# Macaron block: top-1 expert FFN, diagonal state-space scan, top-1 expert FFN

A Trainium2 kernel in raw Bass, and a series of changes to it. Each change is traced through the code, then its result is given.

The kernel routes 4096 tokens to eight experts, runs the expert feed-forward on 39 sorted tiles of 128 rows, passes the result through a state-space scan in eight chunks of 512 tokens, and then routes and runs the experts a second time. In each expert phase Pool gathers and scatters rows, the scalar engine normalises and applies Gelu, the scalar and vector engines split operands into high and low fp16 parts, and the tensor engine transposes and multiplies. In the scan the tensor engine forms state inputs in `bank[2]` and outputs in `ybanks` (banks 4 to 7), while the vector engine runs the recurrence and adds the outputs to the residual in `xs`. Engines are ordered only by counted semaphores, and `idle` issues matmuls whose results nobody reads.

## The inputs

The reference program's inputs, by name, type and shape:

~~~text
L0_attn_u: float32 [1, 4096, 256]
L0_attn_A_real: float32 [128]
L0_attn_A_imag: float32 [128]
L0_attn_B: float32 [128, 256]
L0_attn_C: float32 [256, 128]
L0_ffn_Wr: float32 [256, 8]
L0_ffn_W1: float32 [8, 256, 1024]
L0_ffn_b1: float32 [8, 1024]
L0_ffn_W2: float32 [8, 1024, 256]
L0_ffn_b2: float32 [8, 256]
~~~

## The kernel

This version passes the check below. Parts that the changes do not touch are left out, as marked.

~~~python
import math
from contextlib import ExitStack
import concourse.bass as bass
from concourse import mybir
F32 = mybir.dt.float32
F16 = mybir.dt.float16
BF16 = mybir.dt.bfloat16
I32 = mybir.dt.int32
U32 = mybir.dt.uint32
U8 = mybir.dt.uint8
ALU = mybir.AluOpType
ACT = mybir.ActivationFunctionType
AX = mybir.AxisListType.X
ABSMAX = bass.bass_isa.ReduceOp.absmax
P = 128
T = 4096
D = 256
DC = D // P
E = 8
F = 1024
FC = F // P
N = 128
NJ = T // P
CH = 512
CT = CH // P
NC = T // CH
NT = NJ + E - 1
NTE = NT + NT % 2
PAIRS = 2
RW = D + 2
NB = E + 1
GR = 8
RING = 6
EPS = 1e-5
DT = 0.01
BIG = 8192.0
SX = 2.0 ** 10
TOP = 2.0 ** 14
HB = float(D)
EXPONENT = 0x7F800000
TINY = 1e-30
WE = DC * F
WB = 2 * WE * 2
LAG = 4
NW = 2 * E
class Chain:
    def __init__(self, engine, sem):
        self.engine, self.sem, self.n = engine, sem, 0
    def link(self, instruction):
        instruction.then_inc(self.sem, 1)
        self.n += 1
        self.engine.wait_ge(self.sem, self.n)
def macaron(nc, A):
    u, out = A["L0_attn_u"][0], A["out"][0]
    x1_dram = nc.dram_tensor("x_after_ffn1", [T, RW], F32, kind="Internal").ap()
    rec_dram = {ph: nc.dram_tensor(f"records_{ph}", [T, 4], F32, kind="Internal").ap() for ph in (1, 2)}
    x2_dram = nc.dram_tensor("x_after_ssm", [T, D], F32, kind="Internal").ap()
    ctx = ExitStack()
    with ctx:
        def sb(name, shape, dt=F32):
            return ctx.enter_context(nc.sbuf_tensor(name, shape, dt))
        def sem(name):
            return ctx.enter_context(nc.semaphore(name))
        ARENA = 15872
# ... lines 65 to 105 left out
        eid = sb("eid", [P, NT], I32)
        def view(at, *shape, dt=F32):
            size = 1
            for s in shape:
                size *= s
            words = size // 2 if dt in (F16, BF16) else size
            assert at + words <= ARENA
            a = big[:, 2 * E * WB + 4 * at:2 * E * WB + 4 * (at + words)].bitcast(dt)
            names = "abcd"[:len(shape)]
            if len(shape) == 1:
                return a
            return a.rearrange("p (" + " ".join(names) + ") -> p " + " ".join(names),
                               **{n: s for n, s in zip(names, shape)})
# ... lines 119 to 138 left out
        xng = [view(9728 + k * D, D) for k in range(2)]
        xts = [view(10240 + k * 256, 2, DC, P, dt=F16) for k in range(2)]
        xs = view(0, NJ, RW)
        uns = [view(NJ * RW + k * CT * D, CT, D) for k in range(2)]
        uts = [view(NJ * RW + 2 * CT * D + k * DC * CH, DC, CH) for k in range(2)]
        zz = view(NJ * RW + 2 * CT * D + 2 * DC * CH, 2, CH)
        zb = view(NJ * RW + 2 * CT * D + 2 * DC * CH + 2 * CH, 2, CH)
        hr = [view(NJ * RW + 2 * CT * D + 2 * DC * CH + 4 * CH + k * CH, CH) for k in range(2)]
        aa = view(11264, 2, CH)
        spare = sb("spare", [P, 1])
        ln2 = sb("ln2", [P, 1])
        recf = sb("recf", [P, RING, 4])
        stats = sb("stats", [P, 2, 6])
        var1 = sb("var1", [P, NJ])
        rs = sb("rs", [P, NJ])
        nb = sb("nb", [P, NJ])
        sd = sb("sd", [P, NJ])
        lpart = sb("lpart", [P, CT, E])
        junk = sb("junk", [P, D], BF16)
        banks = ctx.enter_context(nc.psum_tensor("banks", [P, 8 * 512], F32))
        bank = [banks[:, 512 * k:512 * (k + 1)] for k in range(8)]
        dumps = [iota_i[:].bitcast(BF16), junk[:], bank[3][:, 0:D], bank[3][:, D:2 * D]]
        ybanks = banks[:, 4 * 512:8 * 512].rearrange("p (i w) -> p i w", i=CT)
        par_in = sem("par_in")
        xload = [sem(f"xload{c}") for c in range(NC)]
        wload = [sem(f"wload{t}") for t in range(NW)]
        iota_done = sem("iota_done")
        const_done = sem("const_done")
        par_t = sem("par_t")
        par_sb = sem("par_sb")
        dve_chain = sem("dve_chain")
        pool_chain = sem("pool_chain")
        rho_in = sem("rho_in")
# ... lines 172 to 189 left out
        S = {}
# ... lines 191 to 205 left out
        def in_slot(k):
            return len(range(k, NT, RING))
        def weight_parts(e, which):
            a = big[:, (2 * e + which) * WB:(2 * e + which + 1) * WB].bitcast(F16)
            if which == 0:
                a = a.rearrange("p (h w) -> p h w", h=2)
            else:
                a = a.rearrange("p (f h d) -> p h f d", f=FC, h=2)
            return a[:, 0], a[:, 1]
        def raw(e, which):
            a = big[:, (2 * e + which + LAG) * WB:(2 * e + which + LAG + 1) * WB].bitcast(F32)
            return a if which == 0 else a.rearrange("p (f d) -> p f d", f=FC)
# ... lines 218 to 221 left out
        NPAR = 6
        BATCHES = ((0, 1), (1, 3), (3, 5), (5, NC))
        block = ctx.enter_context(nc.Block())
        @block.sync
        def _(sp):
            def load_x(c):
                sp.dma_start(xall[:, c], u_chunks[c]).then_inc(xload[c], 16)
# ... lines 229 to 256 left out
            def store_records(ph):
                sp.wait_ge(S[ph]["rec_ready"], 1)
                sp.dma_start(rec_dram[ph].rearrange("(p j) k -> p j k", p=P), records[:]).then_inc(S[ph]["rec_stored"], 16)
# ... lines 260 to 263 left out
            for c in range(NC):
                sp.dma_start(xs[:, c * CT:(c + 1) * CT, :], x1_chunks[c]).then_inc(s_load[c], 16)
            for c in range(NC):
                sp.wait_ge(s_x2, c + 1)
                sp.dma_start(x2_chunks[c], xs[:, c * CT:(c + 1) * CT, 0:D]).then_inc(s_stored[2 * c // NC], 16)
                if c == NC - 2:
                    load_b2(2)
# ... lines 271 to 274 left out
        def _(pool):
            chain = Chain(pool, pool_chain)
            pool.iota(iota_i[:], [[1, P]], base=0, channel_multiplier=0).then_inc(iota_done, 1)
            pool.iota(part_i[:], [[0, 1]], base=0, channel_multiplier=1).then_inc(iota_done, 1)
            pool.memset(mhalf[:], -0.5).then_inc(iota_done, 1)
# ... lines 280 to 285 left out
            pool.tensor_tensor(shift, xneg, rstd, ALU.mult).then_inc(a_nb, 1)
            def ffn(ph, src, dst):
                s = S[ph]
                table = src
                pool.wait_ge(s["sorted_sb"], 1)
                if ph == 2:
                    for k in range(2):
                        pool.wait_ge(s_stored[k], 16 * (NC // 2))
                def fetch(q):
                    k = q % RING
                    if q >= RING:
                        pool.wait_ge(s["o"], q - RING + 1)
                    for to, source, index in ((xg[k], table, 0), (recf[:, k, :], rec_dram[ph], 1)):
                        if index == 1 and q == 0:
                            pool.wait_ge(s["sorted_all"], 1)
                            pool.wait_ge(s["rec_stored"], 16)
                        pool.indirect_dma_start(to, None, source, bass.IndirectOffsetOnAxis(
                            ap=sorti[:, q, index:index + 1].bitcast(U32), axis=0)).then_inc(s["gath"][k], 16)
                def scatter(q):
                    pool.wait_ge(s["o"], q + 1)
                    pool.indirect_dma_start(dst, bass.IndirectOffsetOnAxis(ap=sorti[:, q, 2:3].bitcast(U32), axis=0),
                                            og[q % 2] if ph == 1 else og[q % 2][:, 0:D], None, bounds_check=T - 1, oob_is_err=False) \
                        .then_inc(s["scat"][q % RING], 16)
                for q in range(RING):
                    fetch(q)
                for q in range(NT):
                    scatter(q)
                    if q + RING < NT:
                        fetch(q + RING)
# ... lines 315 to 325 left out
            def second_norm(of):
                chain.link(pool.tensor_scalar(m2[:, of], m2[:, of], 1.0 / D, EPS, ALU.mult, ALU.add))
                chain.link(pool.tensor_tensor(rstd[:, of], m2[:, of], mhalf[:, of], ALU.pow))
                pool.tensor_tensor(shift[:, of], nmean[:, of], rstd[:, of], ALU.mult).then_inc(s_nb2, 1)
# ... lines 330 to 350 left out
        def _(act):
            def turned_x(c):
                act.wait_ge(a_t, c + 1)
                if c >= 2:
                    act.wait_ge(a_lg, c - 1)
                for d in range(DC):
                    last = act.copy(xt[c % 2][:, d, :], bank[2 * (c % 2) + d][:])
                last.then_inc(a_xt, 1)
            def row_sums(e, which):
                act.wait_ge(wload[2 * e + which], 16)
                src = raw(e, which)
                to = dump if which == 0 else dump.rearrange("p (f d) -> p f d", f=FC)
                n = 2 * e + which
                if n:
                    act.wait_ge(w_sum, n)
                act.activation(to, src, ACT.Abs, accum_out=wsum[:, n:n + 1]).then_inc(w_sum, 1)
            def high_part(e, which):
                hi, lo = weight_parts(e, which)
                n = 2 * e + which
                act.wait_ge(w_sc, e + 1)
                if e >= 2:
                    act.wait_ge(w_lo, n - LAG + 1)
                act.activation(hi, raw(e, which), ACT.Copy, scale=wscale[:, n:n + 1]).then_inc(w_hi, 1)
            def odds(ph):
                act.wait_ge(S[ph]["diff"], 1)
                act.activation(rt[1], rt[0], ACT.Exp, bias=ln2[:, 0:1]).then_inc(S[ph]["exps"], 1)
            turned_x(0)
            turned_x(1)
# ... lines 379 to 396 left out
                if e + 1 < E:
                    row_sums(e + 1, 0)
                    row_sums(e + 1, 1)
                high_part(e, 1)
                if e == 3:
                    odds(1)
            def ffn(ph):
                s = S[ph]
                act.activation(spare[:], mhalf[:, 0:1], ACT.Gelu)
                act.wait_ge(owners, ph)
                act.wait_ge(inv_done, 1)
                def norm(q):
                    if q >= 2:
                        act.wait_ge(s["turned"], q - 1)
                    act.wait_ge(s["gath"][q % RING], q // RING * 32 + 32)
                    act.activation(xng[q % 2], xg[q % RING], ACT.Identity, bias=recf[:, q % RING, 0:1],
                                   scale=recf[:, q % RING, 1:2]).then_inc(s["xn"], 1)
                experts = {}
                def high_x(q):
                    e = experts[q] = act.value_load(eid[0:1, q:q + 1], min_val=0, max_val=E - 1)
                    act.wait_ge(s["turned"], q + 1)
                    if q >= 2:
                        act.wait_ge(s["xt"], q - 1)
                        act.wait_ge(s["m1"], q * 2 - 2)
                    src = bank[6 + q % 2][:, 0:DC * P].rearrange("p (c t) -> p c t", c=DC)
                    act.activation(xts[q % 2][:, 0], src, ACT.Copy, scale=xscale[:, bass.ds(e, 1)]).then_inc(s["xt_hi"], 1)
                norm(0)
                high_x(0)
                norm(1)
                high_x(1)
                norm(2)
                for q in range(NT):
                    e = experts[q]
                    for half in range(2):
                        act.wait_ge(s["m1"], q * 2 + half + 1)
                        if half == 0 and q >= 2:
                            act.wait_ge(s["hsplit"], q * 2 - 2)
                        for f in range(half * 4, half * 4 + 4):
                            src = bank[2 * (q % 2) + half][:, (f % 4) * P:(f % 4 + 1) * P]
                            last = act.activation(hb[q % 2][:, f, :], src, ACT.Gelu,
                                                  bias=b1t[:, bass.ds(e * FC + f, 1)], scale=inv1[:, bass.ds(e, 1)])
                        last.then_inc(s["gelu"], 1)
                    if q + 2 < NT:
                        high_x(q + 2)
                    if q + 3 < NT:
                        norm(q + 3)
            ffn(1)
            act.activation(spare[:], mhalf[:, 0:1], ACT.Exp)
            def normalise(c):
                act.wait_ge(s_nb, 1 + 2 * sum(first <= c for first, last in BATCHES[1:]))
                if c >= 2:
                    act.wait_ge(s_ut, c - 1)
                for i in range(CT):
                    j = c * CT + i
                    act.activation(uns[c % 2][:, i, :], xs[:, j, 0:D], ACT.Identity, bias=nb[:, j:j + 1],
                                   scale=rs[:, j:j + 1]).then_inc(s_un, 1)
            def turned(c):
                act.wait_ge(s_ut, c + 1)
                if c >= 2:
                    act.wait_ge(s_lx, c - 1)
                for d in range(DC):
                    last = act.copy(uts[c % 2][:, d, :], bank[d])
                last.then_inc(s_uts, 1)
            def squares(c):
                act.wait_ge(s_x2, c + 1)
                act.wait_ge(s_nm, c + 1)
                if c >= 1:
                    act.wait_ge(s_sq, c)
                for i in range(CT):
                    j = c * CT + i
                    last = act.activation(dumps[i], xs[:, j, 0:D], ACT.Square, bias=nmean[:, j:j + 1],
                                          accum_out=m2[:, j:j + 1])
                last.then_inc(s_sq, 1)
            normalise(0)
# ... lines 471 to 485 left out
        def _(dve):
# ... lines 487 to 490 left out
            link(dve.tensor_copy(part[:], part_i[:]))
            dve.tensor_scalar(ident[:], iota_r[:], part[:], None, ALU.is_equal).then_inc(const_done, 1)
            dve.tensor_scalar(onesf, iota_r[:], part[:], -1.0, ALU.is_lt, ALU.mult)
            link(dve.tensor_scalar(gbc, iota_r[:], part[:], BIG, ALU.is_equal, ALU.mult))
# ... lines 495 to 523 left out
            def low_part(e, which):
                hi, lo = weight_parts(e, which)
                n = 2 * e + which
                dve.wait_ge(w_hi, n + 1)
                dve.scalar_tensor_tensor(lo, raw(e, which), wscale[:, n:n + 1], hi, ALU.mult, ALU.subtract) \
                    .then_inc(w_lo, 1)
# ... lines 530 to 537 left out
            dve.tensor_copy(bt[:], bank[4][:, 0:DC * N].rearrange("p (c n) -> p c n", c=DC))
            dve.tensor_copy(ct[:, 0:D], bank[4][:, DC * N:DC * N + D]).then_inc(par_sb, 1)
            entry_stats(1)
            dve.wait_ge(ext_t, 1)
# ... lines 542 to 571 left out
            def readout(part):
                col_a, col_b, how = (0, 1, ALU.subtract) if part == 0 else (1, 0, ALU.add)
                tmp = aa[:, part, :]
                link(dve.tensor_scalar(tmp, turn[:, col_b, :], col(15), None, ALU.mult))
                link(dve.scalar_tensor_tensor(back[:, part, :], turn[:, col_a, :], col(14), tmp, ALU.mult, how))
            def bounds_up():
                dve.wait_ge(g_t, 1)
                link(dve.tensor_reduce(gtop[0:NW + E, :], bank[7][0:NW + E, 0:P], AX, ALU.max))
                dve.tensor_scalar(gbc[0:NW + E, :], onesf[0:NW + E, :], gtop[0:NW + E, :], None, ALU.mult) \
                    .then_inc(g_max, 1)
            def product_scales():
# ... lines 583 to 592 left out
                link(dve.reciprocal(hpow[:], hpow[:]))
                dve.tensor_tensor(hscale[:], hscale[:], hpow[:], ALU.mult).then_inc(inv_done, 1)
            je = lambda a: a.rearrange("p (j e) -> p j e", e=E)
            ej = lambda a: a.rearrange("p (e j) -> p e j", e=E)
# ... lines 597 to 599 left out
            first = rt[5][:, NJ:2 * NJ]
            pos = rt[5][:, 2 * NJ:3 * NJ]
            tile = rt[5][:, 3 * NJ:4 * NJ]
            small = lambda k: rt[5][:, 5 * NJ + 8 * k:5 * NJ + 8 * k + 8]
            cnt, tiles, tend, base = small(0), small(1), small(2), small(3)
            onehot = rt[3][:, 0:E * NJ // 2].bitcast(BF16)
            def route_choose(ph):
                s = S[ph]
                link(dve.tensor_reduce(top, logits[:], AX, ALU.max))
                link(dve.tensor_tensor(je(rt[2]), logits[:], over_e(top), ALU.is_equal))
                link(dve.tensor_tensor(je(rt[2]), je(rt[2]), rev[:].unsqueeze(1).to_broadcast([P, NJ, E]), ALU.mult))
                link(dve.tensor_reduce(first, je(rt[2]), AX, ALU.max))
                dve.tensor_tensor(je(onehot), rev[:].unsqueeze(1).to_broadcast([P, NJ, E]), over_e(first),
                                  ALU.is_equal).then_inc(s["onehot"], 1)
                dve.tensor_tensor(je(rt[0]), logits[:], over_e(top), ALU.subtract).then_inc(s["top"], 1)
            def route_odds(ph):
                s = S[ph]
                dve.wait_ge(s["top"], 1)
                dve.wait_ge(a_nb if ph == 1 else s_nb2, ph)
                dve.tensor_tensor(je(rt[0]), je(rt[0]), over_e(rstd), ALU.mult).then_inc(s["diff"], 1)
            def route_count(ph):
                s = S[ph]
                dve.wait_ge(s["counts"], 1)
                total, before = (ej(bank[0][:, 256 * k:256 * k + 256]) for k in (1, 0))
                link(dve.tensor_reduce(cnt, total, AX, ALU.add))
                link(dve.tensor_scalar(tiles.bitcast(I32), cnt, float(P - 1), None, ALU.add))
                link(dve.tensor_scalar(tend.bitcast(I32), tiles.bitcast(I32), 7, None, ALU.arith_shift_right))
                link(dve.scalar_tensor_tensor(base, tend.bitcast(I32), float(P), cnt, ALU.mult, ALU.subtract))
                link(dve.tensor_tensor(total[:, 1:E, 0], total[:, 1:E, 0], base[:, 0:E - 1], ALU.add))
                link(dve.tensor_tensor_scan(rt[4], one[:].to_broadcast([P, E * NJ]), bank[0][:, 256:512], -1.0,
                                            ALU.mult, ALU.add))
                link(dve.tensor_tensor(rt[2], rt[4], bank[0][:, 0:256], ALU.add))
                with nc.allow_low_precision(reason="whole numbers under 2 ** 24, exact as int32"):
                    link(dve.tensor_reduce(tile.bitcast(I32), swap(rt[2]), AX, ALU.max))
            def route_tiles(ph):
                posi = tile.bitcast(I32)
                dve.tensor_scalar(place_i[:, 0], posi, P - 1, None, ALU.bitwise_and)
                link(dve.tensor_scalar(place_i[:, 1], posi, 7, None, ALU.arith_shift_right))
                link(dve.tensor_copy(place_h, place_i.unsqueeze(3).to_broadcast([P, 2, NJ, PAIRS])))
                pairs = lambda a: a.rearrange("p j (k t) -> p j k t", t=PAIRS)
                link(dve.tensor_tensor(
                    pairs(q1), iota_h[:, int(BIG) // P:int(BIG) // P + NTE].rearrange("p (k t) -> p k t", t=PAIRS).unsqueeze(1)
                    .to_broadcast([P, NJ, NTE // PAIRS, PAIRS]),
                    place_h[:, 1].unsqueeze(2).to_broadcast([P, NJ, NTE // PAIRS, PAIRS]), ALU.is_equal))
                dve.tensor_tensor(pairs(sval), pairs(q1),
                                  token_h[:].unsqueeze(2).to_broadcast([P, NJ, NTE // PAIRS, PAIRS]), ALU.mult) \
                    .then_inc(S[ph]["vals"], 1)
            def route_rows(ph, g):
                of = slice(GR * g, GR * g + GR)
                dve.tensor_tensor(
                    onerow[:, of, :].rearrange("p j (k t) -> p j k t", t=PAIRS),
                    iota_h[:].rearrange("p (k t) -> p k t", t=PAIRS).unsqueeze(1).to_broadcast([P, GR, P // PAIRS, PAIRS]),
                    place_h[:, 0, of, :].unsqueeze(2).to_broadcast([P, GR, P // PAIRS, PAIRS]), ALU.is_equal) \
                    .then_inc(S[ph]["row"], 1)
            def route_owners(ph):
                ntc = view(12288, NT, E)
                link(dve.tensor_copy(tiles, tend.bitcast(I32)))
                link(dve.tensor_tensor_scan(tend, one[:].to_broadcast([P, E]), tiles, 0.0, ALU.mult, ALU.add))
                link(dve.tensor_tensor(ntc, iota_r[:, 0:NT].unsqueeze(2).to_broadcast([P, NT, E]),
                                       tend.unsqueeze(1).to_broadcast([P, NT, E]), ALU.is_ge))
                eidf = view(12800, NT)
                link(dve.tensor_reduce(eidf, ntc, AX, ALU.add))
                dve.tensor_scalar(eid[:], eidf, float(E - 1), None, ALU.min).then_inc(owners, 1)
            def route_weigh(ph):
                s = S[ph]
                dve.wait_ge(s["exps"], 1)
                link(dve.tensor_reduce(halfp, je(rt[1]), AX, ALU.add))
                dve.reciprocal(halfp, halfp).then_inc(s["rec_ready"], 1)
            def route_sorted(ph):
                s = S[ph]
                dve.wait_ge(s["rowused"], NJ // GR)
                number = bank[1][:, 0:NT]
                upper, empty, token, high = (view(12928 + NTE * k, NT) for k in range(4))
                dve.tensor_scalar(empty, number, 0.0, BIG, ALU.is_equal, ALU.mult)
                link(dve.tensor_scalar(upper, number, 0.0, None, ALU.is_gt))
                link(dve.tensor_tensor(token, number, upper, ALU.subtract))
                link(dve.scalar_tensor_tensor(token, token, float(T // 2), empty, ALU.add, ALU.add))
                dve.tensor_scalar(sorti[:, :, 0], token, float(T - 1), None, ALU.min).then_inc(s["sorted_sb"], 1)
                dve.wait_ge(s["sorted_sb"], 1)
                dve.tensor_scalar(sorti[:, :, 1], sorti[:, :, 0], P - 1, 5, ALU.bitwise_and, ALU.arith_shift_left)
                dve.tensor_copy(sorti[:, :, 2], token)
                link(dve.tensor_scalar(high.bitcast(I32), sorti[:, :, 0], 7, None, ALU.arith_shift_right))
                dve.tensor_tensor(sorti[:, :, 1], sorti[:, :, 1], high.bitcast(I32), ALU.add).then_inc(s["sorted_all"], 1)
            def ffn(ph):
                s = S[ph]
                dve.wait_ge(owners, ph)
                experts = {}
                def split_x(q):
                    e = experts[q] = dve.value_load(eid[0:1, q:q + 1], min_val=0, max_val=E - 1)
                    src = bank[6 + q % 2][:, 0:DC * P].rearrange("p (c t) -> p c t", c=DC)
                    sc = xscale[:, bass.ds(e, 1)]
                    dve.wait_ge(s["xt_hi"], q + 1)
                    dve.scalar_tensor_tensor(xts[q % 2][:, 1], src, sc, xts[q % 2][:, 0], ALU.mult, ALU.subtract) \
                        .then_inc(s["xt"], 1)
                def split_h(q):
                    sc = hscale[:, bass.ds(experts[q], 1)]
                    if q >= 2:
                        dve.wait_ge(s["m2"], q - 1)
                    for half in range(2):
                        f = slice(4 * half, 4 * half + 4)
                        dve.wait_ge(s["gelu"], q * 2 + half + 1)
                        dve.tensor_scalar(hs[q % 2][:, 0, f, :], hb[q % 2][:, f, :], sc, None, ALU.mult) \
                            .then_inc(s["h_hi"], 1)
                        dve.wait_ge(s["h_hi"], q * 2 + half + 1)
                        dve.scalar_tensor_tensor(hs[q % 2][:, 1, f, :], hb[q % 2][:, f, :], sc,
                                                 hs[q % 2][:, 0, f, :], ALU.mult, ALU.subtract).then_inc(s["hsplit"], 1)
                def result(q):
                    e = experts[q]
                    if q == 0:
                        dve.wait_ge(s["b2in"], 16)
                    dve.wait_ge(s["m2"], q + 1)
                    if q >= 2:
                        dve.wait_ge(s["scat"][(q - 2) % RING], (q - 2) // RING * 16 + 16)
                    o, acc = og[q % 2][:, 0:D], bank[4 + q % 2]
                    i2 = inv2[:, bass.ds(e, 1)]
                    dve.scalar_tensor_tensor(o, acc[:, 0:D], i2, b2b[:, bass.ds(e * D, D)], ALU.mult, ALU.add) \
                        .then_inc(s["o_chain"], 1)
                    dve.wait_ge(s["o_chain"], q + 1)
                    last = dve.scalar_tensor_tensor(o, o, recf[:, q % RING, 2:3], xg[q % RING], ALU.mult, ALU.add)
                    if ph == 1:
                        link(last)
                        link(dve.bn_stats(stats[:, q % 2, :], o))
                        last = dve.bn_aggr(og[q % 2][:, D:D + 2], stats[:, q % 2, :])
                    last.then_inc(s["o"], 1)
                split_x(0)
                split_x(1)
                split_h(0)
                for q in range(NT):
                    if q + 2 < NT:
                        split_x(q + 2)
                    if q + 1 < NT:
                        split_h(q + 1)
                    result(q)
                    if ph == 1:
                        if 8 <= q < 17:
                            double(1 << (q - 8))
                        if q == 18:
                            link(dve.memset(state[:], 0.0))
                        if q in (20, 22):
                            readout((q - 20) // 2)
# ... lines 740 to 785 left out
            ffn(1)
            both = lambda a: a.unsqueeze(1).to_broadcast([P, 2, CH])
            def logits_of(c):
                of = slice(c * CT, (c + 1) * CT)
                if c + 1 < NC:
                    dve.wait_ge(s_y, c + 1)
                    scores, from_x, mean = ybanks[:, :, D:D + E], ybanks[:, :, D + NB:D + NB + E], ybanks[:, :, D + E]
                else:
                    dve.wait_ge(s_ext, 1)
                    ext, from_x = (bank[2][:, 64 * k:64 * k + 4 * w].rearrange("p (i e) -> p i e", e=w)
                                   for k, w in ((0, NB), (1, E)))
                    scores, mean = ext[:, :, 0:E], ext[:, :, E]
                dve.scalar_tensor_tensor(nmean[:, of], mean, -1.0, xs[:, of, D], ALU.mult, ALU.subtract).then_inc(s_nm, 1)
                dve.wait_ge(s_nb, 2 * sum(first <= c for first, last in BATCHES))
                link(dve.tensor_tensor(lpart[:], from_x, sd[:, of].unsqueeze(2).to_broadcast([P, CT, E]), ALU.mult))
                dve.tensor_tensor(logits[:, of, :], lpart[:], scores, ALU.add).then_inc(s_lg, 1)
            def add_y(c):
                dve.wait_ge(s_y, c + 1)
                rows = xs[:, c * CT:(c + 1) * CT, 0:D]
                dve.tensor_tensor(rows, rows, ybanks[:, :, 0:D], ALU.add).then_inc(s_x2, 1)
            for begin, end in BATCHES:
                for c in range(begin, end):
                    dve.wait_ge(s_load[c], 16)
                of = slice(begin * CT, end * CT)
                dve.tensor_scalar(nb[:, of], xs[:, of, D], -1.0, None, ALU.mult).then_inc(s_neg, 1)
            for c in range(NC):
                dve.wait_ge(s_g, c + 1)
                if c >= 1:
                    dve.wait_ge(s_state, c)
                dve.tensor_tensor(zz, turn[:], both(bank[2]), ALU.mult).then_inc(s_mod, 1)
                dve.wait_ge(s_mod, c + 1)
                for part_of in range(2):
                    scan = dve.tensor_tensor_scan(zz[:, part_of, :], rho[:].to_broadcast([P, CH]), zz[:, part_of, :],
                                                  state[:, part_of:part_of + 1], ALU.mult, ALU.add)
                scan.then_inc(s_scan, 1)
                if c >= 1:
                    logits_of(c - 1)
                    add_y(c - 1)
                dve.wait_ge(s_scan, c + 1)
                link(dve.tensor_tensor(zb, zz, back[:], ALU.mult))
                if c >= 2:
                    dve.wait_ge(s_y, c - 1)
                dve.tensor_tensor(hr[c % 2], zb[:, 0, :], zb[:, 1, :], ALU.add).then_inc(s_hr, 1)
            logits_of(NC - 1)
            dve.wait_ge(s_lg, NC)
            route_choose(2)
            add_y(NC - 1)
            route_count(2)
            route_odds(2)
            route_tiles(2)
            for g in range(NJ // GR):
                route_rows(2, g)
            route_weigh(2)
            route_sorted(2)
            route_owners(2)
            ffn(2)
        @block.tensor
        def _(pe):
            pe.wait_ge(const_done, 2)
            pe.wait_ge(par_in, 16 * NPAR)
            for c in range(DC):
                pe.transpose(bank[4][:, c * N:(c + 1) * N], braw[:, c * P:(c + 1) * P], ident[:])
                pe.transpose(bank[4][:, DC * N + c * P:DC * N + (c + 1) * P], craw[:, c, :], ident[:])
            pe.transpose(bank[5][:, 0:E * FC], b1raw, ident[0:E * FC, 0:E * FC])
            for c in range(DC):
                last = pe.matmul(bank[5][:, E * FC:E * FC + E], onesf, wr[:, c, :], start=(c == 0), stop=(c == DC - 1))
            last.then_inc(par_t, 1)
            def turn_rows(src, to, done):
                for d in range(DC):
                    for i in range(CT):
                        last = pe.transpose(to[d][:, i * P:(i + 1) * P], src[:, i, d * P:(d + 1) * P], ident[:])
                last.then_inc(done, 1)
            def idle(times, to, width=P):
                for _ in range(times):
                    pe.matmul(to[:, 0:width], ident[:], turn[:, 0, 0:width], start=True, stop=True)
            def entry_turn(c):
                pe.wait_ge(xload[c], 16)
                if c >= 2:
                    pe.wait_ge(a_xt, c - 1)
                turn_rows(xall[:, c], bank[2 * (c % 2):2 * (c % 2) + 2], a_t)
            entry_turn(0)
            for c in range(NC):
                if c + 1 < NC:
                    entry_turn(c + 1)
                if c == 0:
                    pe.wait_ge(par_sb, DC)
                    for d in range(DC):
                        last = pe.matmul(bank[7][:, 0:NB], craw[:, d, :], wrc[:, d, :], start=(d == 0), stop=(d == DC - 1))
                    last.then_inc(ext_t, 1)
                pe.wait_ge(a_xt, c + 1)
                for i in range(CT):
                    at = (c * CT + i) * E
                    for d in range(DC):
                        last = pe.matmul(bank[6][:, at:at + E], xt[c % 2][:, d, i * P:(i + 1) * P], wrc[:, d, 0:E],
                                         start=(d == 0), stop=(d == DC - 1))
                last.then_inc(a_lg, 1)
            def largest_bounds():
                pe.wait_ge(g_in, 1)
                pe.transpose(bank[7][0:NW + E, 0:P], bound[:], ident[:]).then_inc(g_t, 1)
                pe.wait_ge(g_max, 1)
                pe.matmul(bank[7][:, 256:256 + NW + E], gbc[0:NW + E, :], ident[0:NW + E, 0:NW + E], start=True,
                          stop=True).then_inc(g_all, 1)
            def route(ph):
                s = S[ph]
                onehot = rt[3][:, 0:E * NJ // 2].bitcast(BF16)
                pe.wait_ge(s["onehot"], 1)
                if ph == 1:
                    pe.wait_ge(par_sb, 1 + DC)
                by_expert = onehot.rearrange("p (j e) -> p e j", e=E)
                counted = [bank[0][:, 256 * k:256 * k + 256].rearrange("p (e j) -> p e j", e=E) for k in range(2)]
                pe.matmul(counted[0], earlier[:], by_expert, start=True, stop=True)
                pe.matmul(counted[1], ones[:], by_expert, start=True, stop=True).then_inc(s["counts"], 1)
                if ph == 2:
                    idle(24, bank[2])
                pe.wait_ge(s["vals"], 1)
                for g in range(NJ // GR):
                    pe.wait_ge(s["row"], g + 1)
                    for j in range(GR * g, GR * g + GR):
                        last = pe.matmul(bank[1][:, 0:NTE], onerow[:, j, :], sval[:, j, :], start=(j == 0), stop=(j == NJ - 1))
                    last.then_inc(s["rowused"], 1)
                if ph == 2:
                    idle(24, bank[2])
                pe.wait_ge(owners, ph)
            def ffn(ph):
                s = S[ph]
                def turn_tile(q):
                    pe.wait_ge(s["xn"], q + 1)
                    if q >= 2:
                        pe.wait_ge(s["xt"], q - 1)
                    for d in range(DC):
                        last = pe.transpose(bank[6 + q % 2][:, d * P:(d + 1) * P], xng[q % 2][:, d * P:(d + 1) * P],
                                            ident[:])
                    last.then_inc(s["turned"], 1)
                def weights_of(q):
                    return pe.snap(pe.value_load(eid[0:1, q:q + 1], min_val=0, max_val=E - 1) * (2 * WB))
                def product1(q, w):
                    pe.wait_ge(s["xt"], q + 1)
                    for half in range(2):
                        acc = bank[2 * (q % 2) + half]
                        if q >= 2:
                            pe.wait_ge(s["gelu"], q * 2 - 3 + half)
                        blocks = [[big[:, bass.ds(w + 2 * (wpart * WE + d * F + f * P), 2 * P)].bitcast(F16)
                                   for wpart in range(2) for d in range(DC)] for f in range(4 * half, 4 * half + 4)]
                        for block_of in blocks[0] + blocks[1] + blocks[2] + blocks[3]:
                            pe.lower_ap(block_of, for_matmul_weights=True)
                        for f, weights in enumerate(blocks):
                            n = 0
                            for wpart in range(2):
                                for d in range(DC):
                                    for xpart in range(2 - wpart):
                                        last = pe.matmul(acc[:, f * P:(f + 1) * P], weights[wpart * DC + d],
                                                         xts[q % 2][:, xpart, d, :], start=(n == 0), stop=(n == 5))
                                        n += 1
                        last.then_inc(s["m1"], 1)
                def product2(q, w):
# ... lines 941 to 943 left out
                    for half in range(2):
                        pe.wait_ge(s["hsplit"], q * 2 + half + 1)
                        fs = range(4 * half, 4 * half + 4)
                        parts = [[big[:, bass.ds(w + (WB + (2 * f + h) * 2 * D), 2 * D)].bitcast(F16) for h in range(2)] for f in fs]
                        for block_of in parts[0] + parts[1] + parts[2] + parts[3]:
                            pe.lower_ap(block_of)
                        for f, (high, low) in zip(fs, parts):
                            pe.matmul(acc, hs[q % 2][:, 0, f, :], high, start=(f == 0), stop=False)
                            pe.matmul(acc, hs[q % 2][:, 0, f, :], low, start=False, stop=False)
                            last = pe.matmul(acc, hs[q % 2][:, 1, f, :], high, start=False, stop=(f == FC - 1))
                    last.then_inc(s["m2"], 1)
                turn_tile(0)
                turn_tile(1)
                w = weights_of(0)
                if ph == 1:
                    pe.wait_ge(w_lo, NW)
                product1(0, w)
                for q in range(NT):
                    if q + 1 < NT:
                        w_next = weights_of(q + 1)
                    if q + 2 < NT:
                        turn_tile(q + 2)
                    if q + 1 < NT:
                        product1(q + 1, w_next)
                    product2(q, w)
                    w = w_next
            route(1)
            largest_bounds()
            ffn(1)
            def turn_chunk(c):
                if c >= 1:
                    pe.wait_ge(s_uts, c)
                for i in range(CT):
                    pe.wait_ge(s_un, c * CT + i + 1)
                    for d in range(DC):
                        last = pe.transpose(bank[d][:, i * P:(i + 1) * P], uns[c % 2][:, i, d * P:(d + 1) * P], ident[:])
                last.then_inc(s_ut, 1)
            def into_states(c):
                pe.wait_ge(s_uts, c + 1)
                if c >= 1:
                    pe.wait_ge(s_mod, c)
                for d in range(DC):
                    last = pe.matmul(bank[2], bt[:, d, :], uts[c % 2][:, d, :], start=(d == 0), stop=(d == DC - 1))
                last.then_inc(s_g, 1)
            def out_of_states(c):
                last_one = c + 1 == NC
                if last_one:
                    pe.wait_ge(s_mod, NC)
                if c >= 1:
                    pe.wait_ge(s_lg, c)
                    pe.wait_ge(s_x2, c)
                for i in range(CT):
                    to = bank[2][:, 64 + i * E:64 + (i + 1) * E] if last_one else ybanks[:, i, D + NB:D + NB + E]
                    for d in range(DC):
                        last = pe.matmul(to, uts[c % 2][:, d, i * P:(i + 1) * P], wrc[:, d, 0:E],
                                         start=(d == 0), stop=(d == DC - 1))
                last.then_inc(s_lx, 1)
                if c + 2 >= NC:
                    idle(8 if c + 2 == NC else 16, bank[0])
                pe.wait_ge(s_hr, c + 1)
                if last_one:
                    for i in range(CT):
                        last = pe.matmul(bank[2][:, i * NB:(i + 1) * NB], hr[c % 2][:, i * P:(i + 1) * P], ct[:, D:D + NB],
                                         start=True, stop=True)
                    last.then_inc(s_ext, 1)
                width = D if last_one else D + NB
                for i in range(CT):
                    last = pe.matmul(ybanks[:, i, 0:width], hr[c % 2][:, i * P:(i + 1) * P], ct[:, 0:width], start=True,
                                     stop=True)
                last.then_inc(s_y, 1)
            idle(12, bank[2], CH)
            turn_chunk(0)
            into_states(0)
            turn_chunk(1)
            for c in range(NC):
                if c + 1 < NC:
                    into_states(c + 1)
                if c + 2 < NC:
# ... lines 1022 to 1025 left out
INPUTS = ("L0_attn_u L0_attn_A_real L0_attn_A_imag L0_attn_B L0_attn_C L0_ffn_Wr L0_ffn_W1 L0_ffn_b1 L0_ffn_W2 "
          "L0_ffn_b2").split()
def kernel(**inputs):
    import concourse.bacc as bacc
    import numpy as np
    from concourse.bass_utils import run_bass_kernel_spmd
    nc = bacc.Bacc("TRN2", target_bir_lowering=False, num_devices=1)
    arrays = {name: np.ascontiguousarray(inputs[name]) for name in INPUTS}
    aps = {name: nc.dram_tensor(name, a.shape, F32, kind="ExternalInput").ap() for name, a in arrays.items()}
    aps["out"] = nc.dram_tensor("out", (1, T, D), F32, kind="ExternalOutput").ap()
    macaron(nc, aps)
    return run_bass_kernel_spmd(nc, [arrays], core_ids=[0]).results[0]["out"]
~~~

## The check

Each version is built for the chip and then run in the instruction-level simulator with its race detector on. The run must end, and the outputs must be finite and agree with the reference within bounds. A version can fail by a data race (a PSUM bank conflict among them), a semaphore race, a deadlock, NaN or inf, wrong values, a read of memory that it has not written, or a refusal by the build. The simulator fills memory that was never written with NaN and refuses most reads of bytes that still belong to an earlier tile.

## Change 1, to the kernel above

~~~diff
--- before.py
+++ after.py
@@ -857,7 +857,7 @@
                 last.then_inc(done, 1)
             def idle(times, to, width=P):
                 for _ in range(times):
-                    pe.matmul(to[:, 0:width], ident[:], turn[:, 0, 0:width], start=True, stop=True)
+                    pe.matmul(to[:, 0:width], ident[:], iota_r[:] if width == P else turn[:, 0, 0:width], start=True, stop=True)
             def entry_turn(c):
                 pe.wait_ge(xload[c], 16)
                 if c >= 2:
~~~

The change makes `idle` stream `iota_r` as its moving operand when the width is `P`, and keeps `turn` for other widths. Two things are to be checked: whether `iota_r` has the shape and type of that operand and is fully written before any `idle` reads it, and whether `turn` is complete over all `CH` columns when `idle(12, bank[2], CH)` reads it.

`dve.tensor_scalar(ident[:], iota_r[:], part[:], None, ALU.is_equal).then_inc(const_done, 1)` reads all of `iota_r` and yields the 128-column `ident`, so `iota_r[:]` has the `P` columns of the operand it replaces. It is the real-valued ramp beside the int32 `iota_i`, and `sb` makes F32 where no type is named, which suits a product with the `ident` that transposes fp32 blocks. The tensor engine opens with `pe.wait_ge(const_done, 2)`, and the instruction behind that signal already consumed the whole ramp. The scratch list `dumps` reuses `iota_i`, not `iota_r`, and `route_owners` still needs the ramp in phase 2. Every narrow `idle` finds it written and stable.

For width `CH` the expression still picks `turn`. `idle(12, bank[2], CH)` stands behind `ffn(1)`, whose last `product1` waits for `s["xt"]` at 39. The 39th comes from `split_x(38)`, issued in trip `q` 36 of the in-order vector queue. The nine `double` calls end in trip 16, at argument 256, so all 512 columns are complete.

Verdict: it passes the check.

Result: the version passed the check.

## Change 2, on top of change 1

~~~diff
--- before.py
+++ after.py
@@ -403,8 +403,6 @@
             def ffn(ph):
                 s = S[ph]
                 act.activation(spare[:], mhalf[:, 0:1], ACT.Gelu)
-                act.wait_ge(owners, ph)
-                act.wait_ge(inv_done, 1)
                 def norm(q):
                     if q >= 2:
                         act.wait_ge(s["turned"], q - 1)
@@ -413,6 +411,9 @@
                                    scale=recf[:, q % RING, 1:2]).then_inc(s["xn"], 1)
                 experts = {}
                 def high_x(q):
+                    if q == 0:
+                        act.wait_ge(owners, ph)
+                        act.wait_ge(inv_done, 1)
                     e = experts[q] = act.value_load(eid[0:1, q:q + 1], min_val=0, max_val=E - 1)
                     act.wait_ge(s["turned"], q + 1)
                     if q >= 2:
@@ -458,6 +459,9 @@
                     last = act.copy(uts[c % 2][:, d, :], bank[d])
                 last.then_inc(s_uts, 1)
             def squares(c):
+                if c + 1 == NC:
+                    act.wait_ge(s_y, NC)
+                    act.copy(xs[:, c * CT:NJ, 0:D], ybanks[:, :, 0:D]).then_inc(s_x2, 1)
                 act.wait_ge(s_x2, c + 1)
                 act.wait_ge(s_nm, c + 1)
                 if c >= 1:
@@ -803,11 +807,14 @@
                 dve.wait_ge(s_y, c + 1)
                 rows = xs[:, c * CT:(c + 1) * CT, 0:D]
                 dve.tensor_tensor(rows, rows, ybanks[:, :, 0:D], ALU.add).then_inc(s_x2, 1)
-            for begin, end in BATCHES:
+            def negative_means(k):
+                begin, end = BATCHES[k]
                 for c in range(begin, end):
                     dve.wait_ge(s_load[c], 16)
                 of = slice(begin * CT, end * CT)
                 dve.tensor_scalar(nb[:, of], xs[:, of, D], -1.0, None, ALU.mult).then_inc(s_neg, 1)
+            for k in range(len(BATCHES) - 1):
+                negative_means(k)
             for c in range(NC):
                 dve.wait_ge(s_g, c + 1)
                 if c >= 1:
@@ -821,6 +828,8 @@
                 if c >= 1:
                     logits_of(c - 1)
                     add_y(c - 1)
+                else:
+                    negative_means(len(BATCHES) - 1)
                 dve.wait_ge(s_scan, c + 1)
                 link(dve.tensor_tensor(zb, zz, back[:], ALU.mult))
                 if c >= 2:
@@ -829,10 +838,9 @@
             logits_of(NC - 1)
             dve.wait_ge(s_lg, NC)
             route_choose(2)
-            add_y(NC - 1)
             route_count(2)
+            route_tiles(2)
             route_odds(2)
-            route_tiles(2)
             for g in range(NJ // GR):
                 route_rows(2, g)
             route_weigh(2)
@@ -896,7 +904,7 @@
                 pe.matmul(counted[0], earlier[:], by_expert, start=True, stop=True)
                 pe.matmul(counted[1], ones[:], by_expert, start=True, stop=True).then_inc(s["counts"], 1)
                 if ph == 2:
-                    idle(24, bank[2])
+                    idle(18, bank[2])
                 pe.wait_ge(s["vals"], 1)
                 for g in range(NJ // GR):
                     pe.wait_ge(s["row"], g + 1)
@@ -904,8 +912,7 @@
                         last = pe.matmul(bank[1][:, 0:NTE], onerow[:, j, :], sval[:, j, :], start=(j == 0), stop=(j == NJ - 1))
                     last.then_inc(s["rowused"], 1)
                 if ph == 2:
-                    idle(24, bank[2])
-                pe.wait_ge(owners, ph)
+                    idle(12, bank[2])
             def ffn(ph):
                 s = S[ph]
                 def turn_tile(q):
@@ -953,11 +960,13 @@
                             last = pe.matmul(acc, hs[q % 2][:, 1, f, :], high, start=False, stop=(f == FC - 1))
                     last.then_inc(s["m2"], 1)
                 turn_tile(0)
-                turn_tile(1)
+                idle(8 if ph == 1 else 5, bank[3])
+                pe.wait_ge(owners, ph)
                 w = weights_of(0)
                 if ph == 1:
                     pe.wait_ge(w_lo, NW)
                 product1(0, w)
+                turn_tile(1)
                 for q in range(NT):
                     if q + 1 < NT:
                         w_next = weights_of(q + 1)
@@ -977,7 +986,11 @@
                     pe.wait_ge(s_un, c * CT + i + 1)
                     for d in range(DC):
                         last = pe.transpose(bank[d][:, i * P:(i + 1) * P], uns[c % 2][:, i, d * P:(d + 1) * P], ident[:])
+                    if c == 0 and i + 1 < CT:
+                        idle(1, bank[2])
                 last.then_inc(s_ut, 1)
+                if c == 0:
+                    idle(4, bank[2])
             def into_states(c):
                 pe.wait_ge(s_uts, c + 1)
                 if c >= 1:
@@ -989,9 +1002,10 @@
                 last_one = c + 1 == NC
                 if last_one:
                     pe.wait_ge(s_mod, NC)
-                if c >= 1:
-                    pe.wait_ge(s_lg, c)
-                    pe.wait_ge(s_x2, c)
+                else:
+                    if c >= 1:
+                        pe.wait_ge(s_lg, c)
+                        pe.wait_ge(s_x2, c)
                 for i in range(CT):
                     to = bank[2][:, 64 + i * E:64 + (i + 1) * E] if last_one else ybanks[:, i, D + NB:D + NB + E]
                     for d in range(DC):
~~~

The change has the scalar engine copy the last chunk from `ybanks` into `xs` in place of `add_y(NC - 1)`, and moves or removes several waits, idles and vector steps. Two things are to be checked: whether `ybanks` holds residual plus state output when `squares` copies it over `xs`, and whether the last `out_of_states` writes `ybanks` only after `logits_of` and `add_y` have read the previous chunk.

The output matmul in `out_of_states`, `hr[c % 2]` against `ct[:, 0:width]`, has `start=True`. As the Trainium skill's page "PSUM — Partial Sum Buffer" states, such a matmul overwrites its elements, so `ybanks[:, i, 0:D]` holds the state output alone. The residual is joined only in `add_y`, which adds `ybanks` to `rows`. The diff deletes `add_y(NC - 1)`, and `squares(7)` now copies `ybanks[:, :, 0:D]` over `xs[:, 28:32, 0:D]`. The residual of the last 512 tokens is erased. Seven `add_y` and one copy bring `s_x2` to 8, so every waiter goes on, and the store sends the bare state output to `x2_chunks`.

The last `out_of_states` drops its waits on `s_lg` and `s_x2`, and its first matmuls go to `bank[2]`. It writes `ybanks` only behind `pe.wait_ge(s_hr, c + 1)`, at 8. The eighth `s_hr` is issued behind `logits_of(6)` and `add_y(6)` in the in-order vector queue, so that place holds.

One row in eight enters phase 2 without its residual, and the output is wrong there.

Verdict: it gives wrong values.

Result: the version gave wrong values.

~~~text
output 0 (1, 4096, 256): relative error 3.532e-01 (under 2e-2 is asked for); farthest at (0, 3924, 42): 0.2714735269546509 for -5.2019147872924805
~~~

## Change 3, on top of change 1

~~~diff
--- before.py
+++ after.py
@@ -403,8 +403,6 @@
             def ffn(ph):
                 s = S[ph]
                 act.activation(spare[:], mhalf[:, 0:1], ACT.Gelu)
-                act.wait_ge(owners, ph)
-                act.wait_ge(inv_done, 1)
                 def norm(q):
                     if q >= 2:
                         act.wait_ge(s["turned"], q - 1)
@@ -413,6 +411,9 @@
                                    scale=recf[:, q % RING, 1:2]).then_inc(s["xn"], 1)
                 experts = {}
                 def high_x(q):
+                    if q == 0:
+                        act.wait_ge(owners, ph)
+                        act.wait_ge(inv_done, 1)
                     e = experts[q] = act.value_load(eid[0:1, q:q + 1], min_val=0, max_val=E - 1)
                     act.wait_ge(s["turned"], q + 1)
                     if q >= 2:
@@ -458,6 +459,9 @@
                     last = act.copy(uts[c % 2][:, d, :], bank[d])
                 last.then_inc(s_uts, 1)
             def squares(c):
+                if c + 1 == NC:
+                    act.wait_ge(s_y, NC)
+                    act.copy(xs[:, c * CT:NJ, 0:D], ybanks[:, :, 0:D]).then_inc(s_x2, 1)
                 act.wait_ge(s_x2, c + 1)
                 act.wait_ge(s_nm, c + 1)
                 if c >= 1:
@@ -803,11 +807,14 @@
                 dve.wait_ge(s_y, c + 1)
                 rows = xs[:, c * CT:(c + 1) * CT, 0:D]
                 dve.tensor_tensor(rows, rows, ybanks[:, :, 0:D], ALU.add).then_inc(s_x2, 1)
-            for begin, end in BATCHES:
+            def negative_means(k):
+                begin, end = BATCHES[k]
                 for c in range(begin, end):
                     dve.wait_ge(s_load[c], 16)
                 of = slice(begin * CT, end * CT)
                 dve.tensor_scalar(nb[:, of], xs[:, of, D], -1.0, None, ALU.mult).then_inc(s_neg, 1)
+            for k in range(len(BATCHES) - 1):
+                negative_means(k)
             for c in range(NC):
                 dve.wait_ge(s_g, c + 1)
                 if c >= 1:
@@ -821,6 +828,8 @@
                 if c >= 1:
                     logits_of(c - 1)
                     add_y(c - 1)
+                else:
+                    negative_means(len(BATCHES) - 1)
                 dve.wait_ge(s_scan, c + 1)
                 link(dve.tensor_tensor(zb, zz, back[:], ALU.mult))
                 if c >= 2:
@@ -829,10 +838,9 @@
             logits_of(NC - 1)
             dve.wait_ge(s_lg, NC)
             route_choose(2)
-            add_y(NC - 1)
             route_count(2)
+            route_tiles(2)
             route_odds(2)
-            route_tiles(2)
             for g in range(NJ // GR):
                 route_rows(2, g)
             route_weigh(2)
@@ -896,7 +904,7 @@
                 pe.matmul(counted[0], earlier[:], by_expert, start=True, stop=True)
                 pe.matmul(counted[1], ones[:], by_expert, start=True, stop=True).then_inc(s["counts"], 1)
                 if ph == 2:
-                    idle(24, bank[2])
+                    idle(18, bank[2])
                 pe.wait_ge(s["vals"], 1)
                 for g in range(NJ // GR):
                     pe.wait_ge(s["row"], g + 1)
@@ -904,8 +912,7 @@
                         last = pe.matmul(bank[1][:, 0:NTE], onerow[:, j, :], sval[:, j, :], start=(j == 0), stop=(j == NJ - 1))
                     last.then_inc(s["rowused"], 1)
                 if ph == 2:
-                    idle(24, bank[2])
-                pe.wait_ge(owners, ph)
+                    idle(12, bank[2])
             def ffn(ph):
                 s = S[ph]
                 def turn_tile(q):
@@ -977,7 +984,11 @@
                     pe.wait_ge(s_un, c * CT + i + 1)
                     for d in range(DC):
                         last = pe.transpose(bank[d][:, i * P:(i + 1) * P], uns[c % 2][:, i, d * P:(d + 1) * P], ident[:])
+                    if c == 0 and i + 1 < CT:
+                        idle(1, bank[2])
                 last.then_inc(s_ut, 1)
+                if c == 0:
+                    idle(4, bank[2])
             def into_states(c):
                 pe.wait_ge(s_uts, c + 1)
                 if c >= 1:
@@ -989,17 +1000,21 @@
                 last_one = c + 1 == NC
                 if last_one:
                     pe.wait_ge(s_mod, NC)
-                if c >= 1:
-                    pe.wait_ge(s_lg, c)
-                    pe.wait_ge(s_x2, c)
+                else:
+                    if c >= 1:
+                        pe.wait_ge(s_lg, c)
+                        pe.wait_ge(s_x2, c)
                 for i in range(CT):
                     to = bank[2][:, 64 + i * E:64 + (i + 1) * E] if last_one else ybanks[:, i, D + NB:D + NB + E]
                     for d in range(DC):
                         last = pe.matmul(to, uts[c % 2][:, d, i * P:(i + 1) * P], wrc[:, d, 0:E],
                                          start=(d == 0), stop=(d == DC - 1))
                 last.then_inc(s_lx, 1)
-                if c + 2 >= NC:
-                    idle(8 if c + 2 == NC else 16, bank[0])
+                if last_one:
+                    pe.wait_ge(s_lg, c)
+                    pe.wait_ge(s_x2, c)
+                    for i in range(CT):
+                        pe.matmul(ybanks[:, i, 0:D], ident[:], xs[:, c * CT + i, 0:D], start=True, stop=False)
                 pe.wait_ge(s_hr, c + 1)
                 if last_one:
                     for i in range(CT):
@@ -1008,8 +1023,8 @@
                     last.then_inc(s_ext, 1)
                 width = D if last_one else D + NB
                 for i in range(CT):
-                    last = pe.matmul(ybanks[:, i, 0:width], hr[c % 2][:, i * P:(i + 1) * P], ct[:, 0:width], start=True,
-                                     stop=True)
+                    last = pe.matmul(ybanks[:, i, 0:width], hr[c % 2][:, i * P:(i + 1) * P], ct[:, 0:width],
+                                     start=not last_one, stop=True)
                 last.then_inc(s_y, 1)
             idle(12, bank[2], CH)
             turn_chunk(0)
~~~

The change adds the last chunk's residual on the tensor engine, copies the sum to `xs` on the scalar engine, and moves or removes several waits and idles. Two things are to be checked: whether the `start=False` matmuls add onto the identity products of `xs` in each bank of `ybanks`, and whether `weights_of(0)` reads `eid` only after `route_owners` has written it.

For `c` 7 the tensor engine waits for `s_lg` and `s_x2` at 7, so `logits_of(6)` and `add_y(6)` have read the previous chunk. Four matmuls with `ident[:]`, `start=True, stop=False`, then put `xs[:, c * CT + i, 0:D]` into columns 0 to 255 of banks 4 to 7. The next matmuls go to `bank[2]` alone. The four `hr` matmuls follow with `start=not last_one`, which is False, and `width` 256. The Trainium skill's page "PSUM — Partial Sum Buffer" says that a matmul without the first flag adds where the written bit is set. Each bank had its bits set on exactly these columns, so it holds residual plus state output when `s_y` reaches 8, and the copy in `squares` takes that sum.

`weights_of(0)` stands behind `turn_tile(1)`, which waits for `s["xn"]` at 2. The second `xn` comes from `norm(1)`, issued on the scalar engine after `high_x(0)`, and `high_x(0)` begins with `act.wait_ge(owners, ph)`. `route_owners` signals `owners` on its write of `eid`, so the load is ordered behind it.

Verdict: it passes the check.

Result: the version passed the check.
